# A change to a kernel

A Trainium2 kernel in Tile for eight cores. Each change is traced through the code before it is run; then its result is given, and at the end why.

## The inputs

From the reference program:

~~~python
kernel_name = 'mk_sandwich_d1_jaxref_r4_68d77b'
~~~

The reference program's inputs, by name, type and shape, before any split over the cores:

~~~text
L0_attn_x: bfloat16 [2, 4096, 256]
L0_attn_W_in: bfloat16 [256, 1024]
L0_attn_conv_w: bfloat16 [512, 1, 4]
L0_attn_conv_b: bfloat16 [512]
L0_attn_W_xproj: bfloat16 [512, 48]
L0_attn_W_dt: bfloat16 [16, 512]
L0_attn_b_dt: bfloat16 [512]
L0_attn_A_log: bfloat16 [512, 16]
L0_attn_D_skip: bfloat16 [512]
L0_attn_W_out: bfloat16 [512, 256]
L0_ffn_router: bfloat16 [256, 8]
L0_ffn_experts_gate: bfloat16 [8, 256, 128]
L0_ffn_experts_up: bfloat16 [8, 256, 128]
L0_ffn_experts_down: bfloat16 [8, 128, 256]
L0_ffn_shared_gate: bfloat16 [256, 256]
L0_ffn_shared_up: bfloat16 [256, 256]
L0_ffn_shared_down: bfloat16 [256, 256]
~~~

## The kernel

This version passes the check below. Parts that the changes do not touch are left out, as marked.

~~~python
import numpy as np
import concourse.bass as bass
import concourse.tile as tile
from concourse import mybir
from concourse.masks import make_identity
from concourse.expressions import smax
from collections import defaultdict
from contextlib import ExitStack
BF = mybir.dt.bfloat16
F32 = mybir.dt.float32
ALU = mybir.AluOpType
AF = mybir.ActivationFunctionType
NCH = 4
CH = 1024
TT = 128
EPS = 1e-5
EO = (0, 1, 2, 3, 8, 9, 4, 5, 6, 7)
DAB = 8
TOL = 0.3
DELTA = 0.15
COLS = 3500
WARM = 26
LAT = 0.12
ENG = mybir.EngineType
def input_shard_spec():
    q = ("core_b", "hbm")
    return {
        "L0_attn_W_dt": (None, q),
        "L0_attn_b_dt": (q,),
        "L0_attn_A_log": (q, None),
        "L0_attn_D_skip": (q,),
    }
class Vt:
    def __init__(self, mk, tag=None, bufs=0):
        self.mk, self.tag, self.bufs = mk, tag, bufs
        self.t = mk() if tag is None and mk is not None else None
        self.alloc = tag is None
        self.ops, self.writers = [], []
    def __getitem__(self, k):
        return self.t[k]
class Half:
    def __init__(self, v, b):
        self.v, self.b = v, b
    def __getitem__(self, k):
        return self.v.t[:, self.b][k]
class Op:
    pass
class Sched:
    def __init__(self):
        self.ops = []
    def __call__(self, eng, cost, fn, r=(), w=(), key=0.0, after=(), dma=0.0, lat=0.0):
        o = Op()
        o.alts = eng if isinstance(eng, dict) else {eng: cost}
        o.pen, o.prev = {}, None
        o.tset, o.settab, o.lock = None, None, 0
        o.crit, o.keepwarm, o.warm, o.cols = False, False, False, None
        o.fn, o.key, o.dma, o.lat, o.fin, o.users = fn, key, dma, lat, None, []
        r = [v.v if isinstance(v, Half) else v for v in r]
        w = [v.v if isinstance(v, Half) else v for v in w]
        o.vts = list(dict.fromkeys(r + w))
        deps = set(a for a in after if a is not None)
        for v in r:
            deps.update(v.writers)
# ... lines 64 to 71 left out
    def run(self):
# ... lines 73 to 77 left out
        for o in left:
            for d in o.deps:
                d.users.append(o)
            if o.prev is not None:
                o.nd += 1
                o.prev.users.append(o)
        ready = [o for o in left if o.nd == 0]
        nleft = len(left)
        def slot(o):
            t = 0.0
            for v in o.vts:
                if not v.alloc:
                    q = tags.setdefault(v.tag, [])
                    if len(q) >= v.bufs:
                        for u in q[len(q) - v.bufs].ops:
                            if u.fin is None:
                                return None
                            t = max(t, u.fin + LAT)
            return t
        pe, started, cur, lock = [], False, None, 0
        while nleft:
            best, cand, crit = {}, [], {}
            for o in ready:
                if o.tset is not None and o.tset != cur or o.settab and lock:
                    continue
                t = slot(o)
# ... lines 104 to 119 left out
            for e, st, o, c in cand:
                if not o.crit and st + c > crit.get(e, 1e9) + TOL:
                    continue
                sc = (o.key, st)
                if st <= emn[e] + DELTA and (e not in best or sc < best[e][0]):
                    best[e] = (sc, st, o, c)
            assert best, [(o.fn, o.key) for o in ready]
            e, (sc, st, o, c) = min(best.items(), key=lambda kv: kv[1][1])
            if o.keepwarm:
                started = True
            if o.settab:
                cur = o.settab
            lock += o.lock
            if o.warm and started:
# ... lines 134 to 136 left out
                for v in o.vts:
                    v.alloc = True
                continue
            for v in o.vts:
                if not v.alloc:
                    v.alloc = True
                    tags[v.tag].append(v)
                    v.t = v.mk()
            if e == "T":
# ... lines 146 to 151 left out
                else:
                    o.fn()
                pe.append((st + c, o.cols if o.cols is not None else c * 1950))
            elif len(o.alts) > 1:
                o.fn(e)
            else:
# ... lines 158 to 160 left out
            if o.dma:
                dmafree = max(dmafree, st + c + 1.2) + o.dma
                o.fin = dmafree + 0.6
            o.fin += o.lat + (.1 if e == "T" else 0)
            o.st = st
            ready.remove(o)
# ... lines 167 to 172 left out
def kernel(tc, ins, outs):
    nc = tc.nc
    V, G, S, T, Y = nc.vector, nc.gpsimd, nc.scalar, nc.tensor, nc.sync
# ... lines 176 to 180 left out
    xd = [nc.dram_tensor(f"xd{c}", [96, 2, 8, 64], BF) for c in range(NCH)]
    db = nc.dram_tensor("db", [128, 8, 1024], BF)
    od = [nc.dram_tensor(f"od{c}", [8, 128, 512], BF) for c in range(NCH)]
    with ExitStack() as es:
# ... lines 185 to 194 left out
        uz2 = [const.tile([128, 8, 256], BF, name=f"uzr{c}") for c in range(2)]
        dg2 = [const.tile([128, 8, 1024], BF, name=f"dgr{c}") for c in range(2)]
        uz_r = [uz2[c % 2] for c in range(NCH)]
        dg_r = [dg2[c % 2] for c in range(NCH)]
        yg_r = [const.tile([128, 8, TT], BF, name=f"ygr{c}") for c in range(NCH)]
        xt = [const.tile([128, 2, 256], BF, name=f"xt{c}") for c in range(NCH)]
        xh = const.tile([48, 256], BF, name="xh")
        hmask = const.tile([48, 1], F32, name="hmask")
        xv = x.rearrange("b (c g t) d -> c g t b d", c=NCH, g=2)
        ENGS = {"V": V, "G": G, "S": S}
        O = Sched()
        NS = 16 * NCH
        BB = (0, 1)
        FG = ((0, 512), (512, 512), (1024, 256))
        def C(mk):
            return Vt(mk)
        def W(shape, dt, name, bufs=2, pool=work, tag=None):
            tag = tag or name
            return Vt(lambda: pool.tile(shape, dt, name=name, tag=tag, bufs=bufs), (pool.name if hasattr(pool, "name") else id(pool), tag), bufs)
        def PG(shape, dt, name):
            return Vt(lambda: psg.tile(shape, dt, name=name, tag="g"), "psg", 2)
        def PD(shape, dt, name):
            return Vt(lambda: psd.tile(shape, dt, name=name, tag="dbu"), "psd", 2)
        def D(q, cost, dma, fn, r=(), w=(), key=0.0, after=()):
            return O(q, cost, fn, r, w, key, after, dma=dma)
        class Mark:
            def __init__(self):
                self.writers, self.ops, self.alloc = [], [], True
        XT = [Mark() for _ in range(NCH)]
        XH, HM = Mark(), Mark()
        def load_x(c, key):
            for g in range(2):
                D("Y", .4, .2, lambda g=g: Y.dma_start(out=xt[c][g * 64:(g + 1) * 64], in_=xv[c, g, bass.ds(pid * 64, 64)]), w=[XT[c]], key=key)
# ... lines 228 to 234 left out
        W_in_sb = C(lambda: work.tile([128, 2, 512], BF, name="W_in_sb", tag="dA", bufs=DAB))
        D("S", .1, .8, lambda: S.dma_start(out=W_in_sb[:], in_=ins["L0_attn_W_in"][:, 0:512].rearrange("(k p) c -> p k c", p=128)), w=[W_in_sb], key=-100)
        cw = C(lambda: work.tile([128, 512, 4], BF, name="cw", tag="dA", bufs=DAB))
        D("G", .5, 1.5, lambda: G.dma_start(out=cw[:], in_=ins["L0_attn_conv_w"].rearrange("c o k -> (o c k)").partition_broadcast(128)), w=[cw], key=-101)
        def ctile(shape, dt, name):
            return C(lambda: const.tile(shape, dt, name=name))
# ... lines 241 to 260 left out
        DBZ = Mark()
        def mkid():
            make_identity(nc, ident[:])
# ... lines 264 to 276 left out
        def load_late(after):
            D("Y", .6, .8, lambda: Y.dma_start(out=Wout[:], in_=ins["L0_attn_W_out"].rearrange("(j p) m -> p j m", p=128)), w=[Wout], key=-1, after=after)
            D("Y", .6, .1, lambda: Y.dma_start(out=Wr[:], in_=ins["L0_ffn_router"].rearrange("(k p) e -> p k e", p=128)), w=[Wr], key=-1, after=after)
            for w, (en, sn) in enumerate((("L0_ffn_experts_gate", "L0_ffn_shared_gate"), ("L0_ffn_experts_up", "L0_ffn_shared_up"))):
                for k in range(2):
                    D("Y", .6, .8, lambda w=w, k=k, en=en: Y.dma_start(out=Wgu[:, w, k, 0:1024].rearrange("p (e f) -> p e f", e=8),
                                                                       in_=ins[en][:, k * 128:(k + 1) * 128, :].rearrange("e p f -> p e f")), w=[Wgu], key=1.5, after=after)
                D("Y", .6, .4, lambda w=w, sn=sn: Y.dma_start(out=Wgu[:, w, :, 1024:1280], in_=ins[sn].rearrange("(k p) f -> p k f", p=128)), w=[Wgu], key=1.5, after=after)
            D("Y", .6, 1.5, lambda: Y.dma_start(out=Wd[:, 0:8, :], in_=ins["L0_ffn_experts_down"].rearrange("e p h -> p e h")), w=[Wd], key=2.5, after=after)
            D("Y", .6, .4, lambda: Y.dma_start(out=Wd[:, 8:10, :], in_=ins["L0_ffn_shared_down"].rearrange("(k p) h -> p k h", p=128)), w=[Wd], key=2.5, after=after)
# ... lines 287 to 294 left out
        O("V", .1, lambda: V.tensor_copy(cb32[:], cb16[:]), r=[cb16], w=[cb32], key=-68)
        for k0, s0 in ((0, 32), (32, 0), (64, 0)):
            O("V", .1, lambda k0=k0, s0=s0: V.tensor_copy(Wx96[:, :, k0:k0 + 16], Wx[:, :, s0:s0 + 16]), r=[Wx, Wx96], w=[Wx96], key=-60)
        O("V", .1, lambda: V.tensor_copy(bd32[:], bd16[:]), r=[bd16], w=[bd32], key=-30)
        O("V", .1, lambda: V.tensor_copy(ds32[:], ds16[:]), r=[ds16], w=[ds32], key=-29)
# ... lines 300 to 302 left out
        EXPSET, SILUSET, SPSET = "natural_log_exp_and_others", "silu_and_others", "softplus"
        def tab(name, key, after):
            o = O("S", 1.28, lambda: S.preload_act_table_set(name), key=key, after=after)
            o.settab = name
            return o
        def A(cost, fn, w, **kw):
            hold = w is not None and w != "any"
            o = O("S", cost, fn, after=list(kw.pop("after", ())) + ([expon.get(w)] if hold else []), w=kw.pop("wr", ()), **kw)
            o.tset = EXPSET
            if hold:
                win[w].append(o)
            return o
        def B(cost, fn, w, on, **kw):
            o = O("S", cost, fn, after=list(kw.pop("after", ())) + [on], w=kw.pop("wr", ()), **kw)
            blk[w].append(o)
            return o
        class LN:
            def __init__(self, name, key, w, p=128):
                self.st = W([128, 2, 6], F32, name + "st", tag="lnst", bufs=6)
                self.mv = W([128, 2, 2], F32, name + "mv", tag="lnmv", bufs=6)
                self.rs = W([128, 2, 1], F32, name + "rs", tag="lnrs", bufs=6)
                self.nb = W([128, 2, 1], F32, name + "nb", tag="lnnb", bufs=6)
                self.key, self.w, self.p = key, w, p
            def stats(self, i, src, dep):
                p = self.p
                def f():
                    V.bn_stats(self.st[:p, i, :], src())
                    V.bn_aggr(self.mv[:p, i, :], self.st[:p, i, :])
                O("V", .44, f, r=dep, w=[self.st, self.mv], key=self.key)
            def rstd(self, i0=0, i1=2, nb=True):
                p = self.p
                def f():
                    S.activation(self.rs[:p, i0:i1], self.mv[:p, i0:i1, 1:2], AF.Ln, bias=epst[:p, 0:1])
                    S.activation(self.rs[:p, i0:i1], self.rs[:p, i0:i1], AF.Exp, scale=-0.5)
                if self.w == "G":
                    def pv():
                        G.tensor_tensor(self.rs[:p, i0:i1], self.mv[:p, i0:i1, 1:2], mhalf[:p, i0:i1], ALU.pow)
# ... lines 340 to 342 left out
                    def pw():
                        G.tensor_scalar(self.rs[:p, i0:i1], self.mv[:p, i0:i1, 1:2], EPS, None, ALU.add)
                        G.tensor_tensor(self.rs[:p, i0:i1], self.rs[:p, i0:i1], mhalf[:p, i0:i1], ALU.pow)
# ... lines 346 to 348 left out
                    def g():
                        V.scalar_tensor_tensor(self.nb[:, i0:i1], self.mv[:, i0:i1, 0:1], -1.0, self.rs[:, i0:i1], ALU.mult, ALU.mult)
                    O("V", .08, g, r=[self.mv, self.rs], w=[self.nb], key=self.key + .2)
                return o
            def cent(self, i, dst, src, r, w):
                return O("V", .34, lambda: V.tensor_scalar(dst(), src(), self.mv[:self.p, i, 0:1], None, ALU.subtract), r=list(r) + [self.mv], w=w, key=self.key + .2)
            def scale_add(self, i, dst, src, add, r, w, after=()):
                return O("V", .34, lambda: V.scalar_tensor_tensor(dst(), src(), self.rs[:self.p, i, 0:1], add(), ALU.mult, ALU.add), r=list(r) + [self.rs], w=w,
                         key=self.key + .3, after=after)
            def apply(self, engs, i, dst, src, r, w, key=None):
                p = self.p
                def f(e=None):
                    e = e or next(iter(engs))
                    if e == "V":
                        V.tensor_scalar(dst(), src(), self.mv[:p, i, 0:1], self.rs[:p, i, 0:1], ALU.subtract, ALU.mult)
                    elif e == "S":
                        S.activation(dst(), src(), AF.Identity, scale=self.rs[:p, i, 0:1], bias=self.nb[:p, i, 0:1])
                    else:
                        G.tensor_scalar(dst(), src(), self.rs[:p, i, 0:1], self.nb[:p, i, 0:1], ALU.mult, ALU.add)
# ... lines 368 to 372 left out
        cc = es.enter_context(tc.collective(
            replica_groups=[list(range(8))],
            shared_outs=[t[:] for t in uz2] + [t[:] for t in dg2] + [t[:] for t in yg_r] + [t[:] for t in xd] + [t[:] for t in od],
            sems=5 * NCH + 2))
        def send(i, dst, src, **kw):
            return i, dst, cc.remote_dma_broadcast_einops(dst, src, remote_sem=cc.sems[i], **kw)
        def recv(tok, **kw):
            i, dst, inc = tok
            cc.wait_inc(cc.sems[i], inc, acquire=[dst], **kw)
        ST = [dict() for _ in range(NCH)]
        def F_ln(c, k, w):
            st = ST[c]
            l = LN("l1", k, w)
            xn = W([128, 2, 256], BF, "xn")
# ... lines 387 to 392 left out
            def trp():
                for kk in range(2):
                    for b in BB:
                        T.transpose(tp[:, kk, b, :], xn[:, b, kk * 128:(kk + 1) * 128], ident[:])
            O("T", .35, trp, r=[xn, ident], w=[tp], key=k + .4)
            xnT = st["xnT"] = W([128, 2, 2, 2, 67], BF, "xnT")
            O({"S": .62, "V": .62} if c < 2 else {"S": .62, }, 0, lambda e="S": (S.copy if e == "S" else V.tensor_copy)(xnT[:].rearrange("p k b g t -> p (k b g) t")[:, :, 3:67],
                                                            tp[:].rearrange("p k b (g t) -> p (k b g) t", g=2)), r=[tp], w=[xnT], key=k + .5)
            O("V", .15, lambda: V.tensor_copy(xnT[:].rearrange("p k b g t -> p (k b) g t")[:, :, :, 0:3],
                                              haloT[:].rearrange("p k (b c g i) -> p (k b) c g i", b=2, c=NCH, g=2)[:, :, c]), r=[haloT], w=[xnT], key=k + .6)
        def F_proj(c, k, w, on):
            st = ST[c]
            us = st["us"] = W([128, 8, 2, 128], BF, "us")
            U, Z = st["U"], st["Z"] = Mark(), Mark()
            xnT = st["xnT"]
            usv = lambda: us[:].rearrange("p (b j) w t -> p j w b t", b=2)
            for i in range(4):
                ww, jj = divmod(i, 2)
                kk = k + i * .3 + (.6 if i >= 2 else 0)
                ps = PG([128, 2, 2, 128], F32, "fps") if not (c == 0 and i < 2) else PD([128, 2, 2, 2, 128], F32, "fpd")
                pv = (lambda ps=ps: ps[:]) if not (c == 0 and i < 2) else (lambda ps=ps: ps[:, 0])
                def mm(pv=pv, ww=ww, jj=jj, j2=0, ns=()):
                    ps = pv()
                    j = jj * 2 + j2
                    if ww == 0:
                        for n in ns:
                            T.matmul(ps[:, j2], W4[:, n // 2, n % 2, j * 128:(j + 1) * 128],
                                     xnT[:, n % 2].rearrange("p b g t -> p (b g) t")[:, :, n // 2:n // 2 + 64],
                                     start=(n == 0), stop=(n == 7))
                    else:
                        for q in range(2):
                            T.matmul(ps[:, j2], Wz[:, q, j * 128:(j + 1) * 128],
                                     xnT[:, q].rearrange("p b g t -> p (b g) t")[:, :, 3:67], start=(q == 0), stop=(q == 1))
# ... lines 426 to 442 left out
        def F_x(c, k):
            st = ST[c]
            us, U = st["us"], st["U"]
            us_ = us
            xp = PG([96, 2, 128], F32, "xp")
            def mx():
                usv = us[:].rearrange("p (b j) w t -> p j w b t", b=2)
                for j in range(4):
                    T.matmul(xp[:], Wx96[:, j, :], usv[:, j, 0], start=(j == 0), stop=(j == 3))
# ... lines 452 to 454 left out
            def mb():
                for b in BB:
                    for j in range(4):
                        T.matmul(pb[:, b, :], us[:, b * 4 + j, 0, :], Wx[:, j, 16:32], start=(j == 0), stop=(j == 3))
            O("T", .25, mb, r=[U, Wx], w=[pb], key=k + .1).vts.append(us)
            us.ops.append(O.ops[-1])
            xo = W([96, 2, 128], BF, "xo", bufs=1)
            xs = st["xs"] = W([96, 2, 4, 128], BF, "xs", bufs=1)
            bs = W([128, 2, 4, 16], BF, "bs")
            O("S", .4, lambda: S.copy(xo[0:64], xp[0:64]), r=[xp], w=[xo], key=k + .1)
            O("V", .34, lambda: V.tensor_tensor(xo[64:96], xp[64:96], xo[32:64], ALU.subtract), r=[xp, xo], w=[xo], key=k + .3)
            O("V", .36, lambda: V.tensor_copy(xs[:], xo[:].unsqueeze(2).to_broadcast([96, 2, 4, 128])), r=[xo], w=[xs], key=k + .35)
            O("S", .3, lambda: S.copy(bs[:], pb[:].unsqueeze(2).to_broadcast([128, 2, 4, 16])), r=[pb], w=[bs], key=k + .2)
            DB = st["DB"] = Mark()
            prev = ST[c - 1]["sd"] if c else None
            DBH = st["DBH"] = [Mark(), Mark()]
            for nh in range(2):
                for g in range(2):
                    D("Y", .4, .25, lambda g=g, nh=nh: Y.dma_start(
                        out=bass.AP(db, g * 64 * 8192 + nh * 512, [[8192 + 8, 64], [1024, 8], [1, 8]]),
                        in_=bs[g * 64:g * 64 + 64, :, :, nh * 8:nh * 8 + 8].rearrange("p b q n -> p (b q) n")),
                      r=[bs, DBZ], w=[DB, DBH[nh]], key=k + .4 + .1 * nh, after=[prev])
        def F_send(c, k, gate, dgate=()):
            st = ST[c]
            XD, UZ, DG = st["XD"], st["UZ"], st["DG"] = Mark(), Mark(), [Mark(), Mark()]
            xs, us = st["xs"], st["us"]
            sx = D("G", .1, .6, lambda: recv(send(5 * c, xd[c][:], xs[:].rearrange("p b q (g t) -> p (b q) g t", g=2), rearrange="R p S g t -> S p g R t")),
              r=[xs], w=[XD], key=k, after=gate)
            sx.lat = 1.0
            dts = st["dts"] = W([48, CH], BF, "dts", bufs=1)
            D("Y", .4, .4, lambda: Y.dma_start(out=dts[:], in_=xd[c][32:80].rearrange("p g r t -> p (g r t)")), r=[XD], w=[dts], key=k + .05)
            D("G", .1, 1.5, lambda: recv(send(5 * c + 1, uz_r[c][:], us[:].rearrange("p s w t -> p s (w t)"), rearrange="R p S f -> S p R f")),
              r=[us, st["Z"]], w=[UZ], key=k + .1, after=list(gate) + [sx]).lat = 1.0
            da = list(gate)
            if c == 0:
                dchk = W([48, 1], BF, "dchk", bufs=1)
                da.append(O("G", .1, lambda: G.tensor_copy(dchk[:], dts[:, 0:1]), r=[dts], w=[dchk], key=k + .2))
            for nh in range(2):
                hs = slice(nh * 512, nh * 512 + 512)
                if c == 0:
                    da.append(st["sd"]) if nh else None
                    st["sd"] = D("G", .1, 2.95, lambda hs=hs, nh=nh: recv(send(21 if nh else 4, dg_r[c][:, :, hs], db[:, :, hs], rearrange="R p S f -> S p R f")),
                                 r=[st["DBH"][nh]], w=[DG[nh]], key=k + .3, after=list(da))
                    st["sd"].lat = .6
            if c:
                st["sd"] = D("G", .1, 5.9, lambda: recv(send(5 * c + 4, dg_r[c][:], db[:], rearrange="R p S f -> S p R f")),
                             r=[st["DB"], dts], w=DG, key=k + 1, after=da)
                st["sd"].lat = .6
        def D_sp(c, k, w, on):
            st = ST[c]
            dl = st["delta"] = W([128, CH], F32, "delta")
            v = W([128, 8, 128], BF, "v", bufs=1)
            for hf in range(2):
                sl = slice(hf * 512, hf * 512 + 512)
                dp = PG([128, 512], F32, "dp")
                O("T", .27, lambda dp=dp, sl=sl: T.matmul(dp[:], Wdt[:], st["dts"][:, sl], start=True, stop=True), r=[st["dts"], Wdt], w=[dp], key=k, after=[on])
                B(.62, lambda dp=dp, sl=sl: S.activation(dl[:, sl], dp[:], AF.Softplus, bias=bd32[:, 0:1]), w, on, r=[dp, bd32], wr=[dl], key=k + .1)
                O({"V": .62} if c == 0 else {"G": 1.1}, 0,
                  lambda e="V" if c == 0 else "G", sl=sl, hf=hf: ENGS[e].tensor_tensor(v[:, :, hf * 64:hf * 64 + 64], dl[:, sl].rearrange("p (r t) -> p r t", r=8),
                                                              uz_r[c][:, :, hf * 64:hf * 64 + 64], ALU.mult), r=[dl, st["UZ"]], w=[v], key=k + 1)
            vp = PG([128, 8, 128], BF, "vp")
            def tr():
                for r in range(8):
                    T.transpose(vp[:, r, :], v[:, r, :], ident[:])
            O("T", .53, tr, r=[v], w=[vp], key=k + 1.5)
            vT = st["vT"] = W([128, 8, 128], BF, "vT")
            O({"S": 1.05, "V": 1.1} if c == 0 else {"S": 1.05}, 0, lambda e="S": (S.copy if e == "S" else V.tensor_copy)(vT[:], vp[:]), r=[vp], w=[vT], key=k + 1.7)
        EXPO, CT, DA, DP, HP, HC, YA, HL = {}, {}, {}, {}, {}, {}, {}, {}
        HM_, CL, EX = {}, [None], [None]
        def E_chunk(c, n0, n1, w):
            dl = ST[c]["delta"]
            for n in range(n0, n1):
                dA = DA[16 * c + n] = W([128, CH], F32, "dA", bufs=DAB)
                A(1.06, lambda dA=dA, n=n: S.activation(dA[:], dl[:], AF.Exp, scale=Aneg[:, n:n + 1]), w, r=[dl, Aneg], wr=[dA], key=16 * c + n - 12)
                O.ops[-1].prev, EX[0] = EX[0], O.ops[-1]
        def S_chunk(c):
            st = ST[c]
            vT = st["vT"]
            yp = st["yp"] = Vt(lambda: psy.tile([128, 2, 512], F32, name="yp"), "yp", 1)
            hl = HL[c] = W([128, 16], BF, "hls")
            hm = HM_[c] = [Mark() for _ in range(8)]
            def dskip():
                for hf in BB:
                    T.matmul(yp[:, hf, :], Ddiag[:], uz_r[c][:, :, hf * 64:hf * 64 + 64], start=True, stop=False)
            YA = []
            ya = O("T", .53, dskip, r=[st["UZ"], Ddiag], w=[yp], key=16 * c + 1)
            for n in range(16):
                s = 16 * c + n
                if n % 2 == 0:
                    ct = CT[s // 2] = W([128, 2, CH], BF, "Cbc", bufs=3, pool=big)
                    if s == 0:
                        O("G", .1, lambda ct=ct: G.memset(ct[:, 0, 0:2], 0.0), w=[ct], key=-20, after=[ST[0]["sd"]])
                    cl = D("Y", .4, 1.6, lambda ct=ct, n=n: Y.dma_start(out=ct[:], in_=xd[c][n:n + 2].rearrange("n g r t -> n (g r t)").partition_broadcast(128)),
                      r=[st["XD"], ct], w=[ct], key=s - 3.5, after=[ST[0]["sd"]] if c == 0 else [])
                    cl.prev, CL[0] = CL[0], cl
                    h = HP[s // 2] = W([128, 2, CH], BF, "h", bufs=3, pool=big)
                dA = DA[s]
                dp = PD([128, 2, 512], F32, "dbu")
                def fill(nd=0, dp=dp, n=n):
                    for m in range(nd):
                        T.matmul(dp[:, 0, :], ident[:], zt[:, 0:512], start=True, stop=True)
                    dgv = dg_r[c][:].rearrange("p r (h t n) -> p r h n t", h=2, n=8)
                    for r in range(8):
                        for g in range(2):
                            T.matmul(dp[:, g, r * 64:r * 64 + 64], vT[g * 64:g * 64 + 64, r, :],
                                     dgv[g * 64:g * 64 + 64, r, n // 8, n % 8, :], start=True, stop=True)
                fo = O("T", .28, fill, r=[vT, st["DG"][n // 8]], w=[dp], key=s - 2)
                fo.crit, fo.keepwarm, fo.cols = True, True, 512
                hlp = HL.get(c - 1)
                O("V", 2.24, lambda h=h, dA=dA, dp=dp, n=n: V.tensor_tensor_scan(
                    h[:, n % 2, :], dA[:], dp[:].rearrange("p g f -> p (g f)"), 0.0 if c == 0 else hlp[:, n:n + 1], ALU.mult, ALU.add),
                  r=[dA, dp] + ([HM_[c - 1][n // 2]] if hlp else []), w=[h], key=s)
                if hlp:
                    O.ops[-1].vts.append(hlp)
                    hlp.ops.append(O.ops[-1])
                hc = W([128, CH], BF, "hc", bufs=3)
                if s == NS - 1:
                    for g in BB:
                        ho = O("V", .34, lambda g=g, hc=hc, h=h, ct=ct, n=n: V.tensor_tensor(hc[:, g * 512:(g + 1) * 512], h[:, n % 2, g * 512:(g + 1) * 512],
                                                                                      ct[:, n % 2, g * 512:(g + 1) * 512], ALU.mult), r=[h, ct], key=-100)
                        ho.vts.append(hc)
                        ya = O("T", .27, lambda g=g, hc=hc: T.matmul(yp[:, g, :], ident[:], hc[:, g * 512:(g + 1) * 512], start=False, stop=True), r=[], key=-100, after=[ya, ho])
                        ya.vts += [hc, yp]
                        YA.append(ya)
                    break
                O({"G": 2.1, "V": .62}, 0, lambda e, hc=hc, h=h, ct=ct, n=n: ENGS[e].tensor_tensor(hc[:], h[:, n % 2, :], ct[:, n % 2, :], ALU.mult),
                  r=[h, ct], w=[hc], key=s + .1 if s < NS - 2 else -100).pen = {"V": 0.0 if s >= NS - 2 else 5.0}
                if n % 2 and c < NCH - 1:
                    O("S", .12, lambda h=h, n=n: S.copy(hl[:, n - 1:n + 1], h[:, :, CH - 1]), r=[h], w=[hm[n // 2]], key=s - 30)
                    O.ops[-1].vts.append(hl)
                    hl.ops.append(O.ops[-1])
                def yacc(hc=hc, n=n):
                    for hf in BB:
                        T.matmul(yp[:, hf, :], ident[:], hc[:, hf * 512:(hf + 1) * 512], start=False, stop=(n == 15))
                ya = O("T", .53, yacc, r=[hc], w=[yp], key=s + 1 if s < NS - 3 else -100, after=[ya])
            yg = W([128, 8, 128], BF, "yg", bufs=1)
            k = 16 * c + 9 if c < NCH - 1 else -100
            for g in BB:
                O("V", .62, lambda g=g: V.tensor_tensor(yg[:, :, g * 64:g * 64 + 64], yp[:, g].rearrange("p (r t) -> p r t", r=8),
                                                   uz_r[c][:, :, 128 + g * 64:192 + g * 64], ALU.mult), r=[st["UZ"]] + ([] if YA else [yp]), w=[yg], key=k, after=YA[g:g + 1])
                if YA:
                    O.ops[-1].vts.append(yp)
            YS, YR = Mark(), Mark()
            st["YR"] = YR
            def sy():
                st["ytok"] = send(5 * c + 2, yg_r[c][:], yg[:], rearrange="R p S t -> S p R t")
            st["sy"] = D("G", .1, .75, sy, r=[yg], w=[YS], key=k + .1)
            st["sy"].lat = 1.5
            st["yw"] = O("G", .1, lambda: recv(st["ytok"], block_collective=c < NCH - 1), r=[YS], w=[YR], key=k + .2)
        def P_a(c, k, w):
            st = ST[c]
            tail = c == NCH - 1
            op = (PD if tail else PG)([128, 2, 256], F32, "op")
            def mo(b):
                for q in range(4):
                    T.matmul(op[:, b, :], yg_r[c][:, b * 4 + q, :], Wout[:, q, :], start=(q == 0), stop=(q == 3))
            if tail:
                x1 = st["x1"] = W([128, 2, 256], F32, "x1")
                xn2 = W([128, 2, 256], BF, "xn2", bufs=1)
                xc = W([128, 2, 256], F32, "xc", bufs=1)
                MO, X1, XN = ([Mark(), Mark()] for _ in range(3))
                st["XN"] = XN
                l2 = [LN("l2", k + b, w) for b in BB]
                l3 = [LN("l3", k + b + 2, w) for b in BB]
                for b in BB:
                    O("T", .53, lambda b=b: mo(b), r=[st["YR"], Wout], w=[MO[b]], key=k).vts.append(op)
                    op.ops.append(O.ops[-1])
                for b in BB:
                    l2[b].stats(b, lambda b=b: op[:, b, :], [MO[b]])
                    op.ops.append(O.ops[-1])
                    l2[b].rstd(b, b + 1, nb=False)
                    oc = l2[b].cent(b, lambda b=b: xc[:, b, :], lambda b=b: op[:, b, :], [MO[b]], [])
                    oc.vts.append(xc)
                    op.ops.append(oc)
                    oa = l2[b].scale_add(b, lambda b=b: x1[:, b, :], lambda b=b: xc[:, b, :], lambda b=b: xt[c][:, b, :], [XT[c]], [X1[b]], after=[oc])
                    oa.vts += [xc, x1]
                    x1.writers.append(oa)
                    l3[b].stats(b, lambda b=b: x1[:, b, :], [X1[b]])
                    st["l3r", b] = l3[b].rstd(b, b + 1, nb=False)
                    l3[b].apply({"V": .34}, b, lambda b=b: xn2[:, b, :], lambda b=b: x1[:, b, :], [X1[b]], [XN[b]]).vts.append(xn2)
                st["xn2"] = xn2
                return
            for b in BB:
                O("T", .53, lambda b=b: mo(b), r=[st["YR"], Wout], w=[op], key=k)
                O.ops[-1].tset, O.ops[-1].lock = EXPSET, 1
            l2 = LN("l2", k + .5, w)
            for b in BB:
                l2.stats(b, lambda b=b: op[:, b, :], [op])
            st["l2r"] = l2.rstd(nb=True)
            st["l2r"].lock = -2
            x1 = st["x1"] = W([128, 2, 256], F32, "x1")
            for b in BB:
                l2.apply({"S": .5}, b, lambda b=b: x1[:, b, :], lambda b=b: op[:, b, :], [op], [x1])
            for b in BB:
                O("G", .65, lambda b=b: G.tensor_tensor(x1[:, b, :], x1[:, b, :], xt[c][:, b, :], ALU.add), r=[x1, XT[c]], w=[x1], key=k + 1)
            l3 = LN("l3", k + 1.5, w)
            xn2 = W([128, 2, 256], BF, "xn2", bufs=1)
            for b in BB:
                l3.stats(b, lambda b=b: x1[:, b, :], [x1])
            l3.rstd(nb=True)
            for b in BB:
                l3.apply({"S": .5}, b, lambda b=b: xn2[:, b, :], lambda b=b: x1[:, b, :], [x1], [xn2])
            st["xn2"] = xn2
        def P_b(c, k, w):
            st = ST[c]
            xn2 = st["xn2"]
            tail = c == NCH - 1
            xT = st["xT"] = W([128, 2, 2, 128], BF, "xT", bufs=1)
            tp = PG([128, 2, 2, 128], BF, "tp2")
            for bs in ((0,), (1,)) if tail else (BB,):
                def tr(bs=bs):
                    for q in range(2):
                        for b in bs:
                            T.transpose(tp[:, q, b, :], xn2[:, b, q * 128:(q + 1) * 128], ident[:])
                tro = O("T", .17 * len(bs), tr, r=[st["XN"][bs[0]]] if tail else [xn2], w=[tp], key=k + 2)
                if tail:
                    tro.vts.append(xn2)
                    tpo = O("S" if bs[0] == 0 else "V", .41, lambda e=S.copy if bs[0] == 0 else V.tensor_copy, b=bs[0]: e(xT[:, :, b, :], tp[:, :, b, :]), w=[xT], key=k + 2.1, after=[tro])
                    tpo.vts.append(tp)
                    tp.ops.append(tpo)
                else:
                    O("S", .62, lambda: S.copy(xT[:], tp[:]), r=[tp], w=[xT], key=k + 2.1)
            lg = PG([128, 2, 8], F32, "lg")
            def ml():
                for b in BB:
                    for q in range(2):
                        T.matmul(lg[:, b, :], xT[:, q, b, :], Wr[:, q, :], start=(q == 0), stop=(q == 1))
            O("T", .25, ml, r=[xT, Wr], w=[lg], key=k + 2.2)
            m8, nm = W([128, 2, 8], F32, "m8"), W([128, 2], F32, "nm")
            lgs, ex, sm = W([128, 2, 8], F32, "lgs"), W([128, 2, 8], F32, "ex"), W([128, 2], F32, "sm")
            rc, co = W([128, 2], F32, "rc"), W([128, 2, 8], F32, "co")
            st["co"] = co
            def rt():
                V.tensor_copy(lgs[:], lg[:])
                for b in BB:
                    V.max(m8[:, b, :], lgs[:, b, :])
                if tail:
                    for b in BB:
                        V.tensor_scalar(sh[:, b, :], lgs[:, b, :], m8[:, b, 0:1], None, ALU.subtract)
                else:
                    V.tensor_scalar(nm[:].unsqueeze(2), m8[:, :, 0:1], -1.0, None, ALU.mult)
            if tail:
                sh = W([128, 2, 8], F32, "sh", bufs=1)
                O("V", .5, rt, r=[lg], w=[lgs, m8, sh], key=k + 2.3)
                O("G", .7, lambda: G.tensor_tensor(ex[:], efull[:], sh[:], ALU.pow), r=[efull, sh], w=[ex], key=k + 2.4)
                O("V", .1, lambda: V.tensor_reduce(sm[:], ex[:], mybir.AxisListType.X, ALU.add), r=[ex], w=[sm], key=k + 2.5)
            else:
                O("V", .4, rt, r=[lg], w=[lgs, m8, nm], key=k + 2.3)
            def rx():
                for b in BB:
                    S.activation(ex[:, b, :], lgs[:, b, :], AF.Exp, bias=nm[:, b:b + 1], accum_out=sm[:, b:b + 1])
            if not tail:
                st["rx"] = A(.6, rx, w, r=[lgs, nm], wr=[ex, sm], key=k + 2.4)
            def rco():
                V.reciprocal(rc[:], sm[:])
                for b in BB:
                    V.scalar_tensor_tensor(co[:, b, :], lgs[:, b, :], m8[:, b, 1:2], ex[:, b, :], ALU.is_ge, ALU.mult)
                for b in BB:
                    V.tensor_scalar(co[:, b, :], co[:, b, :], rc[:, b:b + 1], None, ALU.mult)
            O("V", .45, rco, r=[ex, sm, lgs, m8], w=[co, rc], key=k + 2.6)
        def P_gate(c, k, w, on):
            st = ST[c]
            xT = st["xT"]
            tail = c == NCH - 1
            for b in BB:
                st["sg", b] = W([128, 1280], BF, "sg")
            for fi in range(3):
                f0, fn = FG[fi]
                if tail:
                    gp = PD([128, 2, 512], F32, "gpt") if fi < 2 else PG([128, 2, 256], F32, "gpu")
                for b in BB:
                    if not tail:
                        gp = PG([128, 512], F32, "gp")
                    sg = st["sg", b]
                    gv = (lambda gp=gp, b=b, fn=fn: gp[:, b, 0:fn]) if tail else (lambda gp=gp, fn=fn: gp[:, 0:fn])
                    kk = k + .2 * (b * 3 + fi)
                    def mg(gv=gv, b=b, f0=f0, fn=fn):
                        for q in range(2):
                            T.matmul(gv(), xT[:, q, b, :], Wgu[:, 0, q, f0:f0 + fn], start=(q == 0), stop=(q == 1))
                    O("T", .53 * fn / 512, mg, r=[xT, Wgu], w=[gp], key=kk, after=[] if tail else [on])
                    B(.2 + .43 * fn / 512, lambda gv=gv, sg=sg, f0=f0, fn=fn: S.activation(sg[:, f0:f0 + fn], gv(), AF.Silu), w, on, r=[gp], wr=[sg], key=kk + .1)
        def P_up(c, k, kb=1.0):
            st = ST[c]
            tail = c == NCH - 1
            xT, co = st["xT"], st["co"]
            for b in BB:
                sg = st["sg", b]
                ups = []
                kk = k + b * kb
                for fi in range(3):
                    f0, fn = FG[fi]
                    if not tail:
                        up = PG([128, 512], F32, "up")
                    elif fi < 2:
                        if b == 0:
                            st["ut", fi] = PD([128, 2, 512], F32, "upt")
                        up = Half(st["ut", fi], b)
                    else:
                        if b == 0:
                            st["ut", fi] = PG([128, 2, 256], F32, "upu")
                        up = Half(st["ut", fi], b)
                    ups.append(up)
                    def mu(up=up, b=b, f0=f0, fn=fn):
                        for q in range(2):
                            T.matmul(up[:, 0:fn], xT[:, q, b, :], Wgu[:, 1, q, f0:f0 + fn], start=(q == 0), stop=(q == 1))
                    O("T", .53 * fn / 512, mu, r=[xT, Wgu, co, sg], w=[up], key=kk + .2 * fi)
                uc = W([128, 512], BF, "ffu", bufs=2)
                H = st["H", b] = [Mark(), Mark(), Mark()]
                def stt(sg=sg, up=ups[0], b=b, h=0):
                    for e in range(4 * h, 4 * h + 4):
                        V.scalar_tensor_tensor(sg[:, e * 128:(e + 1) * 128], sg[:, e * 128:(e + 1) * 128], co[:, b, e:e + 1],
                                               up[:, (e - 4 * h) * 128:(e - 4 * h + 1) * 128], ALU.mult, ALU.mult)
                def ucp(up=ups[1], b=b, uc=uc):
                    for e in range(4):
                        S.activation(uc[:, e * 128:(e + 1) * 128], up[:, e * 128:(e + 1) * 128], AF.Copy, scale=co[:, b, 4 + e:5 + e])
                O("V", 1.04, stt, r=[ups[0], sg, co], w=[H[0]], key=kk + .1)
                O("S", 1.6, ucp, r=[ups[1], co], w=[uc], key=kk + .3)
                O("V", .35, lambda sg=sg, uc=uc: V.tensor_tensor(sg[:, 512:1024], sg[:, 512:1024], uc[:], ALU.mult), r=[sg, uc], w=[H[1]], key=kk + .6)
                O("V", .35, lambda sg=sg, up=ups[2]: V.tensor_tensor(sg[:, 1024:1280], sg[:, 1024:1280], up[:, 0:256], ALU.mult), r=[sg, ups[2]], w=[H[2]], key=kk + .5)
        def P_dn(c, k, kb=1.0):
            st = ST[c]
            tail = c == NCH - 1
            ff = st["ff"] = W([128, 2, 256], F32, "ff", bufs=1)
            for b in BB:
                sg, H = st["sg", b], st["H", b]
                kk = k + b * kb
                hT = W([128, 10, 128], BF, "hT", bufs=2)
                hpt = PD([128, 10, 128], BF, "hpt") if tail else None
                for e0, e1 in ((0, 6), (6, 10)):
                    hp = hpt if tail else PG([128, 6, 128], BF, "hp")
                    o0 = 0 if tail else e0
                    def th(hp=hp, sg=sg, e0=e0, e1=e1, o0=o0):
                        for e in range(e0, e1):
                            T.transpose(hp[:, e - o0, :], sg[:, EO[e] * 128:(EO[e] + 1) * 128], ident[:])
                    tho = O("T", .067 * (e1 - e0), th, r=[sg] + ([H[0], H[2]] if e0 == 0 else [H[1]]), w=[hp], key=kk + .1 * (e0 != 0))
                    cp = O({"S": .2 + .106 * (e1 - e0), "V": .2 + .106 * (e1 - e0)} if tail else {"S": .2 + .106 * (e1 - e0)}, 0,
                           lambda e="S", hT=hT, hp=hp, e0=e0, e1=e1, o0=o0: (S.copy if e == "S" else V.tensor_copy)(hT[:, e0:e1, :], hp[:, e0 - o0:e1 - o0, :]),
                           r=[] if tail else [hp], w=[hT], key=kk + .2, after=[tho])
                    if tail:
                        cp.vts.append(hp)
                        hp.ops.append(cp)
                fo = PG([128, 256], F32, "fo")
                pm = []
                for e0 in (0, 5):
                    def dn(fo=fo, hT=hT, e0=e0):
                        for e in range(e0, e0 + 5):
                            T.matmul(fo[:], hT[:, e, :], Wd[:, EO[e], :], start=(e == 0), stop=(e == 9))
                    pm = [O("T", .67, dn, r=[hT, Wd], w=[fo], key=kk + .4, after=pm)]
                st["fo", b] = fo
                if not tail:
                    O("S", .4, lambda fo=fo, b=b: S.copy(ff[:, b, :], fo[:]), r=[fo], w=[ff], key=kk + .6)
        def P_fin(c, k, w):
            st = ST[c]
            tail = c == NCH - 1
            ff, x1 = st["ff"], st["x1"]
            l4 = LN("l4", k, w)
            src = (lambda b: st["fo", b][:]) if tail else (lambda b: ff[:, b, :])
            dep = (lambda b: st["fo", b]) if tail else (lambda b: ff)
            if not tail:
                for b in BB:
                    l4.stats(b, lambda b=b: src(b), [dep(b)])
                st["l4r"] = l4.rstd(nb=True)
            ob = W([128, 2, 256], BF, "ob")
            OD = Mark()
            for b in BB:
                if tail:
                    l4 = LN("l4", k + b, "G")
                    l4.stats(b, lambda b=b: src(b), [dep(b)])
                    l4.rstd(b, b + 1, nb=False)
                    oc = l4.cent(b, lambda b=b: ff[:, b, :], lambda b=b: src(b), [dep(b)], [])
                    oc.vts.append(ff)
                    oa = l4.scale_add(b, lambda b=b: ob[:, b, :], lambda b=b: ff[:, b, :], lambda b=b: x1[:, b, :], [x1], [], after=[oc])
                    oa.vts += [ff, ob]
                else:
                    oa = l4.apply({"S": .5}, b, lambda b=b: ff[:, b, :], lambda b=b: src(b), [dep(b)], [])
                    O("G", .65, lambda b=b: G.tensor_tensor(ob[:, b, :], ff[:, b, :], x1[:, b, :], ALU.add), r=[ff, x1], w=[ob], key=k + 1, after=[oa])
                if tail:
                    OD = Mark()
                    so = dg2[0][:, :, b * 256:(b + 1) * 256]
                    D("G", .1, 1.5, lambda b=b, so=so: recv(send(18 if b == 0 else 20, so, ob[:, b, :], repeat="R p f -> S p R f")), w=[OD], key=k + 2, after=[oa]).lat = 1
                    O.ops[-1].vts.append(ob)
                    for g in BB:
                        D("Y", .4, .8, lambda b=b, g=g, so=so: Y.dma_start(
                            out=out[b, c * CH + g * 512:c * CH + (g + 1) * 512, :].rearrange("(r t) d -> t r d", r=8),
                            in_=so[g * 64:g * 64 + 64]), r=[OD], key=k + 3)
            if not tail:
                D("G", .1, 2.9, lambda: recv(send(5 * c + 3, od[c][:], ob[:].rearrange("p b d -> p (b d)"), repeat="R p f -> S R p f")), r=[ob], w=[OD], key=k + 2,
                  after=[ST[NCH - 1]["sy"]] if c >= 1 else []).lat = 1
                for b in BB:
                    for g in range(2):
                        D("Y", .55, 1.6, lambda b=b, g=g: Y.dma_start(out=out[b, c * CH + g * 512:c * CH + (g + 1) * 512, :].rearrange("(r t) d -> r t d", r=8),
                                                                 in_=od[c][:, g * 64:g * 64 + 64, b * 256:(b + 1) * 256]), r=[OD], key=k + 3)
        for i in range(WARM):
            wt = PD([128, 2, 512], F32, "wt")
            def warm(wt=wt):
                for q in range(2):
                    T.matmul(wt[:, q, :], ident[:], zt[:, 0:512], start=True, stop=True)
            O("T", .86 if i < 5 else .52, warm, r=[ident, zt], w=[wt], key=-5).warm = True
        PW, PB = "p", "p"
        eon = tab(EXPSET, -110, [])
        expon[PW] = eon
        lh = LN("lh", -79, PW, p=48)
        lh.stats(0, lambda: xh[:, :], [XH])
        lh.rstd(0, 1, nb=False)
        O("V", .1, lambda: V.tensor_tensor(lh.rs[:48, 0], lh.rs[:48, 0], hmask[:, 0:1], ALU.mult), r=[lh.rs, HM], w=[lh.rs], key=-78.8)
        xnh = ctile([48, 256], BF, "xnh")
        lh.apply({"V": .3}, 0, lambda: xnh[:], lambda: xh[:], [XH], [xnh])
        hps = PG([128, 2, 48], BF, "hps")
        def trh():
            for k in range(2):
                T.transpose(hps[:, k, :], xnh[:, k * 128:(k + 1) * 128], ident[0:48, 0:48])
        O("T", .2, trh, r=[xnh, ident], w=[hps], key=-78.5)
        O("V", .2, lambda: V.tensor_copy(haloT[:], hps[:]), r=[hps], w=[haloT], key=-78.4)
        F_ln(0, -80, PW)
        F_ln(1, -60, None)
        A(.2, lambda: S.activation(Aneg[:], al16[:], AF.Exp), PW, r=[al16], wr=[Aneg], key=-45)
        O("V", .1, lambda: V.tensor_scalar(Aneg[:], Aneg[:], -1.0, None, ALU.mult), r=[Aneg], w=[Aneg], key=-10)
        siluon = tab(SILUSET, -66, list(win[PW]))
        F_proj(0, -65, PB, siluon)
        F_x(0, -64.3)
        F_send(0, -60, ())
        F_proj(1, -40, PB, siluon)
        spon = tab(SPSET, -36, list(blk[PB]))
        D_sp(0, -35, PB, spon)
        expon[0] = tab(EXPSET, -4, list(blk[PB]))
        F_x(1, -30)
        load_late([ST[0]["sd"]])
        load_x(2, 1.2)
        load_x(3, 1.3)
        for c in range(NCH):
            k0 = 16 * c
            E_chunk(c, 0, 16, "any")
            S_chunk(c)
            q0 = k0 - 8
            if c >= 1:
                P_a(c - 1, q0 - 14, "any")
            if c >= 2:
                P_up(c - 2, q0 - 2)
                P_dn(c - 2, q0)
                P_fin(c - 2, q0 + 4, "any")
            if c + 1 < NCH:
                F_send(c + 1, q0 + (5 if c else 0), [ST[c - 1]["yw"]] if c else [])
            if c + 2 < NCH:
                F_ln(c + 2, q0 + 3, "any")
            if c + 1 < NCH:
                sp = tab(SPSET, k0 + 12, ST[c + 1]["dts"].writers + (ST[c + 2]["xnT"].writers if c + 2 < NCH else []))
                D_sp(c + 1, q0 + 10, c, sp)
                if c + 2 < NCH:
                    sl = tab(SILUSET, q0 + 10, list(blk[c]))
                    F_proj(c + 2, q0 + 11, c, sl)
                expa = tab(EXPSET, q0, list(blk[c]))
                if c + 2 < NCH:
                    F_x(c + 2, q0 + 13)
            if c >= 1:
                P_b(c - 1, q0 - 14, "any")
                sl = tab(SILUSET, k0 + 12, [ST[c - 1]["rx"]] + ([expa] if c + 1 < NCH else []))
                P_gate(c - 1, q0 + 11.5, (c, "g"), sl)
                tab(EXPSET, q0, list(blk[c, "g"]))
        a, z = NCH - 2, NCH - 1
        k0 = NS
        P_up(a, k0 - 2)
        P_dn(a, k0)
        P_fin(a, k0 + 4, "any")
        P_a(z, -90, "any")
        sl = tab(SILUSET, k0 + 6, [ST[a]["l4r"], ST[z]["l3r", 0], ST[z]["l3r", 1]])
        P_b(z, -85, NCH)
        P_gate(z, -80, NCH, sl)
        P_up(z, -79)
        P_dn(z, -78)
        P_fin(z, -76, "any")
        O.run()
~~~

## The check

Each version is built for the chip and then run in the instruction-level simulator with its race detector on. The run must end, and the outputs must be finite and agree with the reference within bounds. A version can fail by a data race, a semaphore race, a deadlock, NaN or inf, wrong values, a read of memory that it has not written, or a refusal by the build. The simulator fills memory that was never written with NaN and refuses most reads of bytes that still belong to an earlier tile. Tile gives a tile its slot at its first write; tiles of one tag take their slots in the order in which the code first writes them, while other ready work may be reordered; a deadlock over slots is found when the kernel is built. The race detector takes semaphore waits and drains, with what follows from them, as order. Queue order serves between TensorE's matmuls and transposes, except in the row-tile case below; on another engine it does not order a compute instruction's write after an earlier compute instruction's read, whatever the distance. It also counts as data races, when nothing orders them, two engines on one PSUM bank and 32-partition quadrant, reads included; two matmuls from different row tiles of one tiling mode into one bank and quadrant; and two Pool instructions in which different Q7 cores both read or both write the same 16 partitions, the cores being counted from each operand's start partition. A wait on an engine's compute instruction covers its earlier compute instructions. Most reads of SBUF or PSUM bytes last written under another tensor's name are refused, padding included.

## Change 1, to the kernel above

~~~diff
--- before.py
+++ after.py
@@ -600,7 +600,7 @@
                 st["ytok"] = send(5 * c + 2, yg_r[c][:], yg[:], rearrange="R p S t -> S p R t")
             st["sy"] = D("G", .1, .75, sy, r=[yg], w=[YS], key=k + .1)
             st["sy"].lat = 1.5
-            st["yw"] = O("G", .1, lambda: recv(st["ytok"], block_collective=c < NCH - 1), r=[YS], w=[YR], key=k + .2)
+            st["yw"] = O("G", .1, lambda: recv(st["ytok"], block_collective=True), r=[YS], w=[YR], key=k + .2)
         def P_a(c, k, w):
             st = ST[c]
             tail = c == NCH - 1
@@ -837,7 +837,16 @@
                         D("Y", .4, .8, lambda b=b, g=g, so=so: Y.dma_start(
                             out=out[b, c * CH + g * 512:c * CH + (g + 1) * 512, :].rearrange("(r t) d -> t r d", r=8),
                             in_=so[g * 64:g * 64 + 64]), r=[OD], key=k + 3)
-            if not tail:
+            if c in (NCH - 3, NCH - 2):
+                so = dg2[0][:, :, 512:1024] if c == NCH - 2 else dg2[1][:, :, 0:512]
+                D("G", .1, 3.0, lambda: recv(send(5 * c + 3, so, ob[:].rearrange("p b d -> p (b d)"), repeat="R p f -> S p R f")), r=[ob], w=[OD], key=k + 2,
+                  after=[ST[NCH - 1]["yw"]]).lat = 1
+                for b in BB:
+                    for g in BB:
+                        D("Y", .4, .8, lambda b=b, g=g: Y.dma_start(
+                            out=out[b, c * CH + g * 512:c * CH + (g + 1) * 512, :].rearrange("(r t) d -> t r d", r=8),
+                            in_=so[g * 64:g * 64 + 64, :, b * 256:(b + 1) * 256]), r=[OD], key=k + 3)
+            elif not tail:
                 D("G", .1, 2.9, lambda: recv(send(5 * c + 3, od[c][:], ob[:].rearrange("p b d -> p (b d)"), repeat="R p f -> S R p f")), r=[ob], w=[OD], key=k + 2,
                   after=[ST[NCH - 1]["sy"]] if c >= 1 else []).lat = 1
                 for b in BB:
@@ -913,8 +922,8 @@
         a, z = NCH - 2, NCH - 1
         k0 = NS
         P_up(a, k0 - 2)
-        P_dn(a, k0)
-        P_fin(a, k0 + 4, "any")
+        P_dn(a, -96)
+        P_fin(a, -95, "any")
         P_a(z, -90, "any")
         sl = tab(SILUSET, k0 + 6, [ST[a]["l4r"], ST[z]["l3r", 0], ST[z]["l3r", 1]])
         P_b(z, -85, NCH)
~~~

### Trace

1. Hunks in order.
   - `st["yw"]`: `block_collective=c < NCH - 1` becomes `True`. Only chunk 3 changes, semaphore 17 (5*3+2).
   - `P_fin`, new branch for c = 1 and 2: the result goes to SBUF slices, `dg2[1][:, :, 0:512]` for c = 1 and `dg2[0][:, :, 512:1024]` for c = 2, on semaphores 8 and 13, after `ST[3]["yw"]`. Four DMAs on Y then read the slice into `out`. The old branch now serves c = 0 alone, with `od[0]`.
   - `P_dn(a, ...)` and `P_fin(a, ...)` get keys -96 and -95 in place of 64 and 68. Tags they allocate from: psg, `hT`, `ff`, `ob`, the LN tags.

2. Does `ST[3]["yw"]` exist when `P_fin(1)` and `P_fin(2)` are built? `P_fin(c - 2)` runs in the loop for c = 2 and 3. At c = 2 it builds P_fin(0), which takes the `elif` and never touches the key. At c = 3, `S_chunk(3)` runs first and sets `st["yw"]`, then `P_fin(1)` reads it. `P_fin(2)` comes after the loop. The name resolves.

3. Shapes. `ob` is [128, 2, 256], rearranged to [128, 512]. The destination slice is [128, 8, 512], so `"R p f -> S p R f"` has p = 128, R = 8, f = 512. The tail uses the same pattern with f = 256. The Y read is `so[g*64:g*64+64, :, b*256:(b+1)*256]`, [64, 8, 256]. Its target for c = 1, g = 1 is rows 1536 to 2048, viewed as t r d = [64, 8, 256]. Partition t of half g from core r gives row r*64 + t, the row that the old `r t d` form gave. Data stay BF throughout, so no DMA cast arises on Y. Partitions are dim 0 alone.

4. Closures. Lambdas run later, in `O.run()`. The send's lambda has no default for `so`, `c` or `ob`, but each is bound once per `P_fin` call on this path; the reassignment of `so` inside the loop belongs to the tail call. `b` and `g` are defaults. Right values are used.

5. Do the slices collide with each other or with the tail? The tail writes `dg2[0]` columns 0:256 and 256:512; c = 2 writes 512:1024 of the same tile; c = 1 writes `dg2[1]`. All three are disjoint, so sends may overlap in time.

6. Can a remote write strike a tile that a peer still reads? `dg_r[c] = dg2[c % 2]`, so `dg2[1]` is last read by chunk 3's `fill`, steps s = 48 to 63, and last written by chunk 3's `sd`. Follow core B: the `fill` of n = 15 feeds `dp`, then the scan, then `hc`, then the matmul into `yp` with `stop=True`, then `yg`, then `sy` sends `yg` to every core. Middle step n = 7 reaches the same `yp` through `yacc`. `dgv` of either half therefore has no reader left on B when B's `yg` leaves.
   Core A's `yw` waits for the increments of that broadcast, then A sends `ob`. So B's PE read precedes A's write, provided A's send cannot move ahead of A's wait. `ob` of chunk 1 has no data link to `yg_r[3]`, which is where `block_collective` matters.

7. Is that send held behind the wait? The `after` entry makes `run` emit `yw`'s function before the send's. The first hunk also sets `block_collective=True` on that very wait, which by its name and its use in chunks 0 to 2 keeps later collectives behind it. In chunks 0 and 1 the same flag guards reuse: `F_send(c+1)` is gated on `ST[c-1]["yw"]` before overwriting the shared `uz_r` and `dg_r` slots. Here the same form stands for chunk 3. The order closes. For `dg2[0]`, chunk 2's readers lie even earlier.

8. Semaphores. The list has 5*4 + 2 = 22 entries, 0 to 21. Indices 8 and 13 were already those of `5 * c + 3`, one send and one wait each. The tail holds 18 and 20, chunk 0's halves 4 and 21. No index gains a second user.

9. Can the blocking wait hang? Cores run one program, with `pid` used for addresses. `yw` follows `sy` through `YS`, and `sy` needs only work that the scheduler placed before it. Sends emitted before `yw` wait on nothing later; sends after it wait for every core's `sy`, which each core issues before its own `yw`. No circle forms.

10. Slots under delayed release. Assuming the default `bufs=2`, `ob` of chunk 3 takes the slot of chunk 1, whose send now waits for `yw`(3). Chunk 3's `ob` itself comes from `yg_r[3]`, also after `yw`(3). So the holder completes first. Chunk 0's `ob` is released by an unblocked send.

11. Slots under the new keys. `ff` has one buffer. Could `fo` of chunk 2 fill both psg slots while waiting for `ff` of chunk 1, which itself needs psg? `hT` has two buffers, so chunk 2's second `hT` needs `dn` of chunk 1, b = 1, finished; that matmul already holds its `fo`, and `S.copy` then drains it without any new slot. Chunk 1's transposes precede too. The pair cannot block.
    For z, `ff` of chunk 3 follows chunk 2's adds, and the silu load waits for `ST[a]["l4r"]`, which does not depend on z. Earlier keys only favour chunk 2's work. Parts of `run` and `apply` are left out; the printed `slot` grants a slot only after the holder's operations finish.

12. The Y reads follow the wait: `r=[OD]`, with `recv` acquiring `so`, so the staged bytes are written under `dg2`'s own name before they are read. All eight R blocks arrive before the full count is met. Local PE reads of `dg2` are covered by step 6, since a core's own `yg` counts among the broadcasts.

13. Weighing. The riskiest new access is the remote write of chunk 1's result into `dg2[1]`, last read by chunk 3's matmuls on every peer. It is closed by `after=[ST[NCH - 1]["yw"]]` together with `block_collective=True`. Shapes, rows, semaphores and slots agree, and no failure was found. A pass is forecast, with the remainder on the unprinted scheduler lines.

Verdict before the run: it passes the check (chance of passing: 82 in 100).

### Result

The version passed the check.

## Why change 1 passed

A near version failed with a data race:

~~~text
concourse.bass_interp.WorkerRaceCondition: Worker process crashed during simulation: 1 (exit code 1), 2 (exit code 1), 3 (exit code 1), 4 (exit code 1), 6 (exit code 1), 7 (exit code 1), 8 (exit code 1)
Worker 1 raised bass_rust.RaceCondition: Multi-core race on dgr1_119: prior op issued by core 0, current op issued by core 6 (detected on core 0)
WRITE(dgr1_119) without proper synchronization with prior op READ(dgr1_119) which is core 0 PE instruction #2712, but this WRITE is only synchronized with core 0 PE instructions through #2686.
[cut]
~~~

From that version to this one:

~~~diff
--- before.py
+++ after.py
@@ -601,5 +601,5 @@
             st["sy"] = D("G", .1, .75, sy, r=[yg], w=[YS], key=k + .1)
             st["sy"].lat = 1.5
-            st["yw"] = O("G", .1, lambda: recv(st["ytok"], block_collective=c < NCH - 1), r=[YS], w=[YR], key=k + .2)
+            st["yw"] = O("G", .1, lambda: recv(st["ytok"], block_collective=True), r=[YS], w=[YR], key=k + .2)
         def P_a(c, k, w):
             st = ST[c]
~~~

The risky place is `so = dg2[0][:, :, 512:1024] if c == NCH - 2 else dg2[1][:, :, 0:512]`. A pushed `ob` lands in every peer's staging slice, and `dg2[1]` is still read by chunk 3's `fill` matmuls through `dgv`.

What proves a peer has finished is its `yg`: `fill`, scan, `hc`, the `yp` matmuls, the gating into `yg`, then `sy`. A core that has really waited for all of semaphore 17 knows that every peer's `fill` is over.

By default the wait is only a declaration. It makes this core's later accesses of `yg_r[3]` wait, and the chunk 1 and 2 sends touch `ob` and `dg2`, not `yg_r[3]`. So `after=[ST[NCH - 1]["yw"]]` alone fixes only the place in the emitted order. With `block_collective=True` the wait runs on Pool and holds this collective's later sends, which is the rule that decides the case.

The near version differs in that flag alone, since `c < NCH - 1` is false for chunk 3. Its message names the fault: a WRITE of `dgr1_119` issued by core 6 against a READ by core 0's PE instruction #2712, with synchronisation reaching only #2686. Of the sends placed after that wait, only chunk 1's result send writes `dg2[1]`, so it is the writer. In the printed code PE reads that tile only in `fill`, and chunk 3's `fill` is the last to do so, so it is the reader.

The trace in hindsight. The forecast was right. Steps 6 and 7 decided it: the peer's reads were traced into `yg`, and the ordering was tied to `block_collective=True`.

Step 7 inferred the flag's effect "by its name and its use in chunks 0 to 2", a guess that turned out true.

Step 13 credits `after=` together with the flag, which fits: the first places the send later, the second holds it.

Step 8's recount holds: 5*4 + 2 = 22, with 8, 13 and 17 used once each.

Steps 10 and 11 rest partly on left-out lines of `run` and `apply`; the pass settles the slot doubts for the build, and the hang doubt of step 9 for the simulator. Chip: not run.

To carry over. When a remote push is given a destination that peers read in compute, check that the wait proving those reads finished actually holds the sender's later sends, as `block_collective=True` does, and is not merely emitted before them.
